# A change to a kernel

A Trainium2 kernel in raw Bass. Each change is traced through the code before it is run; then its result is given, and at the end why.

## The inputs

From the reference program:

~~~python
kernel_name = 'mk_dlrm_tower_d1_rec_r8_a4c6dd'
~~~

The reference program's inputs, by name, type and shape:

~~~text
dense_ctx: float32 [2048, 16]
ids: int32 [2048, 16]
tbl_0: float32 [1000, 16]
tbl_1: float32 [1250, 16]
tbl_2: float32 [125000, 16]
tbl_3: float32 [12500, 16]
tbl_4: float32 [1250, 16]
tbl_5: float32 [1250, 16]
tbl_6: float32 [12500, 16]
tbl_7: float32 [125000, 16]
tbl_8: float32 [12500, 16]
tbl_9: float32 [1000, 16]
tbl_10: float32 [125000, 16]
tbl_11: float32 [12500, 16]
tbl_12: float32 [12500, 16]
tbl_13: float32 [125000, 16]
tbl_14: float32 [125000, 16]
tbl_15: float32 [1000, 16]
r_x0: float32 [2048, 39, 16]
W_top1: float32 [272, 512]
b_top1: float32 [512]
W_top2: float32 [512, 256]
b_top2: float32 [256]
W_top3: float32 [256, 1]
L0_rec_w: float32 [16, 16, 16]
L0_rec_alpha: float32 [624, 16]
L0_rec_hv: float32 [16, 16, 1]
~~~

## The kernel

This version passes the check below.

~~~python
import concourse.bass as bass
from concourse import mybir
from contextlib import ExitStack
F32 = mybir.dt.float32
BF16 = mybir.dt.bfloat16
I32 = mybir.dt.int32
F16 = mybir.dt.float16
ALU = mybir.AluOpType
ACT = mybir.ActivationFunctionType
AX = mybir.AxisListType
P = 128
B = 2048
NT, D = 16, 16
NE = NT * D
F, H, K = 39, 16, 16
NW = 8
N1, N2 = 512, 256
SUB = 2
W = SUB * P
STEPS = B // W
LOOPS = (STEPS - 2) // 2
NXR, NSC = 5, 2
NOH = 6
QUADS = H // 4
PB = 5 * QUADS
HALF = PB // 2
X3 = 3 * F
VOCAB = [1000, 1250, 125000, 12500, 1250, 1250, 12500, 125000, 12500, 1000, 125000, 12500, 12500, 125000, 125000, 1000]
DENSE_PAIRS = [(0, 1), (9, 15)]
DENSE = [t for pair in DENSE_PAIRS for t in pair]
NPAIR, NDENSE = len(DENSE_PAIRS), len(DENSE)
GATHERED = [14, 2, 3, 4, 5, 6, 7, 8, 10, 11, 12, 13]
E_WINDOWS = [[14, 2, 3, 4, 5, 6, 13], [6, 7, 8, 10, 11, 12, 13]]
E_WINDOW_OF = [0, 1, 0]
A_COLS = D * 6
B_COL = GATHERED.index(6) * D
NG = len(GATHERED) * D
VP = 125
CHUNKS = {t: VOCAB[t] // VP for t in DENSE}
CHUNK0 = {t: sum(CHUNKS[v] for v in DENSE[:n]) for n, t in enumerate(DENSE)}
NCH = sum(CHUNKS.values())
NA = 5
WINDOW = [min((NE * f) // F, NE - NW) for f in range(F)]
def meets(tables):
    return [c for c in range(3) if any((WINDOW[f] + i) // D in tables for f in range(16 * c, min(16 * c + 16, F)) for i in range(NW))]
assert sorted(GATHERED + DENSE) == list(range(NT))
assert all(t in E_WINDOWS[E_WINDOW_OF[c]] for t in GATHERED for c in meets([t]))
OH_TERMS = [(c, n) for c in range(3) for n in range(NPAIR) if c in meets(DENSE_PAIRS[n])]
NOT = len(OH_TERMS)
C_ID, C_SE, C_BD, C_ROW = 0, P, 4 * P, 4 * P + K
C_END = C_ROW + NCH
B_SX, B_SO, B_ID = 0, 3 * P, (3 + NOT) * P
B_END = B_ID + P
DG, DD = 4, 4
V_W, V_HV, V_B1 = 0, DD * H, DD * H + DD
V_B2, V_W3 = V_B1 + N1 // P, V_B1 + N1 // P + N2 // P
V_END = V_W3 + N2 // P
def interaction_tower(nc, T, out):
    with ExitStack() as ctx:
        def sb(name, shape, dt=F32):
            return ctx.enter_context(nc.sbuf_tensor(name, shape, dt))
        def sem(name):
            return ctx.enter_context(nc.semaphore(name))
        const = sb("const", [P, C_END])
        ident = const[:, C_ID:C_ID + P]
        sel_e = const[:, C_SE:C_SE + 3 * P].rearrange("p (c r) -> p c r", c=3)
        bd_mask = const[:, C_BD:C_BD + K]
        vocab_row = const[:, C_ROW:C_ROW + NCH]
        const_b = sb("const_b", [P, B_END], BF16)
        sel_x = const_b[:, B_SX:B_SX + 3 * P].rearrange("p (c r) -> p c r", c=3)
        ident_b = const_b[:, B_ID:B_ID + P]
        sel_o = const_b[:, B_SO:B_SO + NOT * P].rearrange("p (t r) -> p t r", t=NOT)
        sel_a = sb("sel_a", [P, NA, DG, DD * 64], BF16)
        small = sb("small", [P, NA + NCH, D])
        small_rest = sb("small_rest", [P, NA + NCH, D])
        small_parts = sb("small_parts", [P, NA + NCH, 4, D], BF16)
        idx_flat = sb("idx_flat", [P, NDENSE * B // P], I32)
        idx_flat16 = sb("idx_flat16", [P, NDENSE * B // P], F16)
        idx = sb("idx", [VP, NDENSE, B], F16)
        onehot = [sb(f"onehot{n}", [VP, B], BF16) for n in range(NOH)]
        oh_t = sb("oh_t", [P, NPAIR, B], BF16)
        oh_now = sb("oh_now", [P, NPAIR, W], BF16)
        al_t = sb("al_t", [P, 3, DD, P])
        vectors = sb("vectors", [P, V_END])
        w_t = vectors[:, V_W:V_W + DD * H].rearrange("p (d h) -> p d h", d=DD)
        hv_t = vectors[:, V_HV:V_HV + DD]
        b1 = vectors[:, V_B1:V_B1 + N1 // P]
        b2 = vectors[:, V_B2:V_B2 + N2 // P]
        w3 = vectors[:, V_W3:V_W3 + N2 // P]
        w_diag = sb("w_diag", [P, DD, H * K])
        c01 = sb("c01", [P, 2, H, 32])
        c2 = sb("c2", [P, H // 2, 32])
        w1 = sb("w1", [P, 2, N1])
        w1d = sb("w1d", [64, N1])
        w2 = sb("w2", [P, N1 // P, N2])
        ids = [sb(f"ids{u}", [P, SUB, NT], I32) for u in range(2)]
        x_in = [sb(f"x_in{u}", [P, SUB, F * H]) for u in range(2)]
        e_nat = [sb(f"e_nat{u}", [P, SUB, NG + D]) for u in range(2)]
        x_parts = sb("x_parts", [P, SUB, H, X3], BF16)
        x_part = [x_parts[:, :, :, n * F:(n + 1) * F] for n in range(3)]
        x_rest = sb("x_rest", [P, SUB, H, F])
        x_t = [sb(f"x_t{u}", [X3, H, W], BF16) for u in range(2)]
        e_t = sb("e_t", [P, 2, W])
        dense_all = sb("dense_all", [64, B])
        dense_t = sb("dense_t", [64, W])
        e_rep = [sb(f"e_rep{u}", [P, 3, W]) for u in range(2)]
        prod = sb("prod", [P, PB, 2 * W])
        z = sb("z", [P, 2, W])
        h1 = sb("h1", [P, N1 // P, W])
        h2 = sb("h2", [P, N2 // P, W])
        y = sb("y", [P, B // P])
        y_t = sb("y_t", [B // P, P])
        xr = [ctx.enter_context(nc.psum_tensor(f"xr{k}", [P, 512], F32)) for k in range(NXR)]
        sc = [ctx.enter_context(nc.psum_tensor(f"sc{k}", [P, 512], F32)) for k in range(NSC)]
        zp = ctx.enter_context(nc.psum_tensor("zp", [P, 512], F32))
        AL_BANK = (zp, xr[4], sc[0])
        C_BANK = (zp[:, 0:256], zp[:, 256:512], xr[4][:, 0:256])
        const_in, vectors_in, mlp_in = sem("const_in"), sem("vectors_in"), sem("mlp_in")
        ids_in = [sem(f"ids_in{u}") for u in range(2)]
        x_loaded = [sem(f"x_loaded{u}") for u in range(2)]
        gathered = [sem(f"gathered{u}") for u in range(2)]
        e_read = [sem(f"e_read{u}") for u in range(2)]
        y_out = sem("y_out")
        yt_mm, yt_ready = sem("yt_mm"), sem("yt_ready")
        y_turn = sem("y_turn")
        turn = sem("turn")
        small_in, idx_in, idx_cast, idx_out = (sem(n) for n in ("small_in", "idx_in", "idx_cast", "idx_out"))
        idx_all = [sem(f"idx_all{n}") for n in range(NDENSE)]
        const_b_in, sel_a_in = sem("const_b_in"), sem("sel_a_in")
        small_hi, small_left, small_mid, small_lo = (sem(n) for n in ("small_hi", "small_left", "small_mid", "small_lo"))
        oh_ready = [sem(f"oh_ready{n}") for n in range(NOH)]
        oh_read = [sem(f"oh_read{n}") for n in range(NOH)]
        oh_kept = sem("oh_kept")
        oh_now_ready = sem("oh_now_ready")
        dense_ready = sem("dense_ready")
        zeroed = sem("zeroed")
        diag_ready = sem("diag_ready")
        al_mm, al_ready = sem("al_mm"), sem("al_ready")
        c_mm, c_ready = sem("c_mm"), sem("c_ready")
        hi_done, rest_done, mid_done, lo_done = sem("hi_done"), sem("rest_done"), sem("mid_done"), sem("lo_done")
        sc_full = [sem(f"sc_full{k}") for k in range(NSC)]
        sc_free = [sem(f"sc_free{k}") for k in range(NSC)]
        xr_full = [sem(f"xr_full{k}") for k in range(NXR)]
        mult = [sem(f"mult{k}") for k in range(NXR)]
        contracted = [sem(f"contracted{a}") for a in range(2)]
        z_ready = sem("z_ready")
        ONE = 1
        MLP_USES = ["a0", "a1", "b0", "b1", "y"]
        NEXT_USES = ["x0", "x1", "x2", "x3", "eT", "e01", "e2"]
        MIXED = ["a0", "a1", "b0", "x0", "x1", "x2", "b1", "x3", "eT", "y", "e01", "e2"]
        ORDER = {"pro": NEXT_USES, "first": MIXED, "mid": MIXED, "last": MLP_USES, "end": MLP_USES}
        PER_STEP = len(MIXED)
        assert PER_STEP % NSC == 0 and PB % NXR == 0 and sorted(MIXED) == sorted(MLP_USES + NEXT_USES)
        PER_XR = PB // NXR
        USES0 = len(NEXT_USES)
        AT = {"pro": 0, "first": USES0, "mid": USES0, "last": USES0 + PER_STEP * (STEPS - 1),
              "end": USES0 + PER_STEP * (STEPS - 1) + len(MLP_USES)}
        def scratch(name, phase, s):
            n = AT[phase] + ORDER[phase].index(name)
            return n % NSC, n // NSC + (PER_STEP // NSC * s if phase == "mid" else 0)
        OH_ORDER = [(t, c) for pair in DENSE_PAIRS for c in range(max(CHUNKS[t] for t in pair)) for t in pair if c < CHUNKS[t]]
        x_dram = T["r_x0"].rearrange("(s j p) f h -> p s j (f h)", p=P, j=SUB)
        ids_dram = T["ids"].rearrange("(s j p) t -> p s j t", p=P, j=SUB)
        idx_dram = nc.dram_tensor("idx16", [NDENSE, B], F16, kind="Internal").ap()
        block = ctx.enter_context(nc.Block())
        @block.sync
        def _(sp):
            def load_ids(s, u):
                sp.dma_start(ids[u][:], ids_dram[:, bass.ds(s, 1)].rearrange("p o j t -> p (o j) t")).then_inc(ids_in[u], 16)
            def load_x(s, u):
                sp.dma_start(x_in[u][:], x_dram[:, bass.ds(s, 1)].rearrange("p o j c -> p (o j) c")).then_inc(x_loaded[u], 16)
            sp.dma_start(idx_flat[:], T["small_ids"].rearrange("t (a n) -> (t a) n", a=P // NDENSE)).then_inc(idx_in, 16)
            load_ids(0, 0)
            sp.dma_start(small[:], T["alpha_and_tables"]).then_inc(small_in, 16)
            sp.dma_start(const[:], T["const"]).then_inc(const_in, 16)
            load_x(0, 0)
            sp.wait_ge(idx_cast, 1)
            sp.dma_start(idx_dram.rearrange("t (a n) -> (t a) n", a=P // NDENSE), idx_flat16[:]).then_inc(idx_out, 16)
            sp.dma_start(const_b[:], T["const_b"]).then_inc(const_b_in, 16)
            sp.wait_ge(idx_out, 16)
            for n in range(NDENSE):
                sp.dma_start(idx[:, n, :], idx_dram[n:n + 1, :].to_broadcast([VP, B])).then_inc(idx_all[n], 16)
            sp.dma_start(vectors[:], T["vectors"]).then_inc(vectors_in, 16)
            sp.dma_start(sel_a[:].rearrange("p m g r -> p (m g r)"), T["sel_a"]).then_inc(sel_a_in, 16)
            load_ids(1, 1)
            load_x(1, 1)
            sp.dma_start(w1[:], T["W_top1_z"]).then_inc(mlp_in, 16)
            sp.dma_start(w2[:], T["W_top2"].rearrange("(c p) n -> p c n", p=P)).then_inc(mlp_in, 16)
            sp.dma_start(w1d[:], T["W_top1_dense"]).then_inc(mlp_in, 16)
            sp.dma_start(dense_all[:], T["dense_ctx_t"]).then_inc(mlp_in, 16)
            def ahead(i, u):
                s = 2 * i + u
                sp.wait_ge(gathered[u], 16 * SUB * len(GATHERED) * (i + 1))
                load_ids(s + 2, u)
                sp.wait_ge(rest_done, s + 1)
                load_x(s + 2, u)
            with sp.Fori(0, STEPS // 2 - 1) as i:
                ahead(i, 0)
                ahead(i, 1)
        MLP = 16 * 4
        @block.gpsimd
        def _(pool):
            with pool.Fori(0, STEPS // 2) as i:
                for u in range(2):
                    pool.wait_ge(ids_in[u], 16 * i + 16)
                    pool.wait_ge(e_read[u], i + ONE)
                    pool.sem_inc(turn, 1)
                    for j in range(SUB):
                        for n, t in enumerate(GATHERED):
                            nc.gpsimd.indirect_dma_start(
                                e_nat[u][:, j, n * D:(n + 1) * D], None, T[f"tbl_{t}"],
                                bass.IndirectOffsetOnAxis(ap=ids[u][:, j, t:t + 1], axis=0)).then_inc(gathered[u], 16)
        @block.scalar
        def _(act):
            def hi(i, u):
                act.wait_ge(x_loaded[u], 16 * i + 16)
                nc.scalar.activation(x_part[0], x_in[u][:].rearrange("p j (f h) -> p j h f", h=H),
                                     ACT.Copy).then_inc(hi_done, 1)
            def mid(s):
                act.wait_ge(rest_done, s + 1)
                nc.scalar.activation(x_part[1], x_rest[:], ACT.Copy).then_inc(mid_done, 1)
            act.sem_inc(z_ready, ONE)
            act.wait_ge(small_in, 16)
            act.wait_ge(zeroed, 3)
            nc.scalar.activation(small_parts[:, :, 0, :], small[:], ACT.Copy).then_inc(small_hi, 1)
            act.wait_ge(small_left, 1)
            nc.scalar.activation(small_parts[:, :, 1, :], small_rest[:], ACT.Copy).then_inc(small_mid, 1)
            hi(0, 0)
            mid(0)
            def copy_al():
                for c in range(2):
                    act.wait_ge(al_mm, c + 1)
                    nc.scalar.activation(al_t[:, c], AL_BANK[c][:].rearrange("p (d r) -> p d r", d=DD), ACT.Copy).then_inc(al_ready, 1)
                act.wait_ge(al_mm, 3)
                al2 = AL_BANK[2][:, 0:DD * 64].rearrange("p (d r) -> p d r", d=DD)
                for half in range(2):
                    nc.scalar.activation(al_t[:, 2, :, 64 * half:64 * half + 64], al2, ACT.Copy).then_inc(al_ready, 1)
            def copy_c():
                act.wait_ge(c_mm, 3)
                act.wait_ge(zeroed, 5)
                for c in range(3):
                    c_ps = C_BANK[c].rearrange("p (q a k) -> p q a k", a=2, k=K)
                    for a in range(2):
                        if c < 2:
                            dst = c01[:, c].rearrange("p (q a) k -> p q a k", a=2)[:, :, a, 16 * a:16 * a + 16]
                            src = c_ps[:, :, a, :]
                        else:
                            dst = c2[64 * a:64 * a + 64, :, 16 * a:16 * a + 16]
                            src = c_ps[64 * a:64 * a + 64, :, a, :]
                        nc.scalar.activation(dst, src, ACT.Copy).then_inc(c_ready, 1)
            def keep(n, banks):
                last = max(k for k in range(NCH) if OH_ORDER[k][0] in DENSE_PAIRS[n])
                act.wait_ge(oh_read[last % NOH], last // NOH + 1)
                for g in banks:
                    nc.scalar.activation(oh_t[:, n, g * 512:(g + 1) * 512], xr[g][:], ACT.Copy).then_inc(oh_kept, 1)
            def dense_slice(s):
                nc.scalar.activation(dense_t[:], dense_all[:, bass.ts(s, W)], ACT.Copy).then_inc(dense_ready, 1)
            def oh_slice(s):
                nc.scalar.activation(oh_now[:], oh_t[:, :, bass.ts(s, W)], ACT.Copy).then_inc(oh_now_ready, 1)
            def empty(name, phase, s, u):
                k, before = scratch(name, phase, s)
                bank, free, m = sc[k], sc_free[k], int(name[1]) if name[0] in "abx" else 0
                act.wait_ge(sc_full[k], before + 1)
                if name == "eT":
                    act.sem_inc(e_read[u], 1)
                    nc.scalar.activation(e_t[:], bank[:].rearrange("p (a n) -> p a n", a=2), ACT.Copy).then_inc(free, 1)
                elif name == "e01":
                    nc.scalar.activation(e_rep[u][:, 0:2, :], bank[:].rearrange("p (a n) -> p a n", a=2), ACT.Copy).then_inc(free, 1)
                elif name == "e2":
                    nc.scalar.activation(e_rep[u][:, 2, :], bank[:, 0:W], ACT.Copy).then_inc(free, 1)
                elif name[0] == "x":
                    nc.scalar.activation(x_t[u][:, 4 * m:4 * m + 4, :], bank[0:X3, :].bitcast(BF16).rearrange("p (h n) -> p h n", h=4),
                                         ACT.Copy).then_inc(free, 1)
                elif name[0] == "a":
                    nc.scalar.activation(h1[:, 2 * m, :], bank[:, 0:W], ACT.Relu, bias=b1[:, 2 * m:2 * m + 1])
                    nc.scalar.activation(h1[:, 2 * m + 1, :], bank[:, W:2 * W], ACT.Relu, bias=b1[:, 2 * m + 1:2 * m + 2]).then_inc(free, 1)
                elif name[0] == "b":
                    nc.scalar.activation(h2[:, m, :], bank[:, 0:W], ACT.Relu, bias=b2[:, m:m + 1]).then_inc(free, 1)
                else:
                    act.sem_inc(y_turn, 1)
                    done = {"mid": s - 1, "last": STEPS - 2, "end": STEPS - 1}[phase]
                    nc.scalar.activation(y[:, bass.ts(done, SUB)], bank[:, 0:SUB], ACT.Copy).then_inc(free, 1)
            def step(i, s, u, phase):
                if phase != "last":
                    hi(i, 1 - u)
                for name in ORDER[phase]:
                    if name == "a1" and phase != "last":
                        mid(s + 1)
                    if name == "y":
                        act.wait_ge(contracted[1], s + 1 + ONE)
                        nc.scalar.activation(z[:], zp[:].rearrange("p (a n) -> p a n", a=2), ACT.Copy).then_inc(z_ready, 1)
                    if name == "e01":
                        act.wait_ge(mult[(PB - 1) % NXR], PER_XR * s + ONE)
                    if phase == "first" and name in MLP_USES:
                        k, before = scratch(name, phase, s)
                        act.wait_ge(sc_full[k], before + 1)
                        act.sem_inc(sc_free[k], 1)
                    else:
                        empty(name, phase, s, 1 - u)
                    if name == "a1":
                        dense_slice(s)
                        if phase != "last":
                            oh_slice(s + 1)
            for name in NEXT_USES[:4]:
                empty(name, "pro", 0, 0)
            copy_al()
            keep(0, range(4))
            copy_c()
            nc.scalar.activation(oh_now[:, 0, :], oh_t[:, 0, 0:W], ACT.Copy)
            empty("eT", "pro", 0, 0)
            act.wait_ge(oh_read[(NCH - 1) % NOH], (NCH - 1) // NOH + 1)
            nc.scalar.activation(oh_now[:, 1, :], xr[0][:, 0:W], ACT.Copy).then_inc(oh_now_ready, 1)
            keep(1, range(1))
            act.wait_ge(mlp_in, MLP)
            for name in ("e01", "e2"):
                empty(name, "pro", 0, 0)
            step(0, 0, 0, "first")
            with act.Fori(0, LOOPS) as i:
                step(i + 1, 2 * i + 1, 1, "mid")
                step(i + 1, 2 * i + 2, 0, "mid")
            step(0, STEPS - 1, 1, "last")
            for name in ORDER["end"]:
                empty(name, "end", 0, 0)
            act.wait_ge(yt_mm, 1)
            nc.scalar.activation(y_t[:], zp[0:B // P, 0:P], ACT.Copy).then_inc(yt_ready, 1)
            act.wait_ge(yt_ready, 1)
            act.dma_start(out.rearrange("(c p) o -> c (p o)", p=P), y_t[:]).then_inc(y_out, 16)
            act.wait_ge(y_out, 16)
        @block.vector
        def _(dve):
            def rest(i, u, s):
                dve.wait_ge(hi_done, s + 1)
                dve.wait_ge(x_loaded[u], 16 * i + 16)
                nc.vector.tensor_tensor(x_rest[:], x_in[u][:].rearrange("p j (f h) -> p j h f", h=H),
                                        x_part[0], ALU.subtract).then_inc(rest_done, 1)
            def low(u, s):
                dve.wait_ge(mid_done, s + 1)
                nc.vector.tensor_tensor(x_part[2], x_rest[:], x_part[1],
                                        ALU.subtract).then_inc(lo_done, 1)
            def diagonal():
                dve.wait_ge(vectors_in, 16)
                for dd in range(DD):
                    nc.vector.scalar_tensor_tensor(
                        out=w_diag[:, dd].rearrange("p (h k) -> p h k", k=K),
                        in0=w_t[:, dd].rearrange("p (h o) -> p h o", o=1).to_broadcast([P, H, K]), scalar=hv_t[:, dd:dd + 1],
                        in1=bd_mask.rearrange("p (o k) -> p o k", o=1).to_broadcast([P, H, K]), op0=ALU.mult, op1=ALU.mult).then_inc(diag_ready, 1)
            for k in range(NXR):
                dve.sem_inc(mult[k], ONE)
            nc.vector.memset(small_parts[:, :, 3, :], 0.0).then_inc(zeroed, 1)
            for u in range(2):
                nc.vector.memset(e_nat[u][:, :, NG:], 0.0).then_inc(zeroed, 1)
            dve.wait_ge(idx_in, 16)
            nc.vector.tensor_copy(idx_flat16[:], idx_flat[:]).then_inc(idx_cast, 1)
            nc.vector.memset(c01[:], 0.0).then_inc(zeroed, 1)
            nc.vector.memset(c2[:], 0.0).then_inc(zeroed, 1)
            dve.wait_ge(small_hi, 1)
            nc.vector.tensor_tensor(small_rest[:], small[:], small_parts[:, :, 0, :], ALU.subtract).then_inc(small_left, 1)
            dve.wait_ge(small_mid, 1)
            nc.vector.tensor_tensor(small_parts[:, :, 2, :], small_rest[:], small_parts[:, :, 1, :], ALU.subtract).then_inc(small_lo, 1)
            rest(0, 0, 0)
            dve.wait_ge(const_in, 16)
            for n, (t, c) in enumerate(OH_ORDER):
                if c == 0:
                    dve.wait_ge(idx_all[DENSE.index(t)], 16)
                if n >= NOH:
                    dve.wait_ge(oh_read[n % NOH], n // NOH)
                row = CHUNK0[t] + c
                nc.vector.tensor_scalar(onehot[n % NOH][:], idx[:, DENSE.index(t), :], vocab_row[0:VP, row:row + 1], None,
                                        ALU.is_equal).then_inc(oh_ready[n % NOH], 1)
                if n == 1:
                    low(0, 0)
                if n == 9:
                    diagonal()
            dve.wait_ge(oh_read[(NCH - 1) % NOH], (NCH - 1) // NOH + 1)
            for g in range(1, 4):
                nc.vector.tensor_copy(oh_t[:, NPAIR - 1, g * 512:(g + 1) * 512], xr[g][:]).then_inc(oh_kept, 1)
            def step(i, s, u, phase):
                for name in ("e01", "e2"):
                    k, before = scratch(name, "pro", 0) if phase == "first" else scratch(name, "mid", s - 1)
                    dve.wait_ge(sc_free[k], before + 1)
                for b in range(PB):
                    k, q = b % NXR, b // NXR
                    c = (b % 5) // 2
                    dve.wait_ge(xr_full[k], PER_XR * s + q + 1)
                    if b % HALF == 0:
                        dve.wait_ge(contracted[b // HALF], s + ONE)
                    nc.vector.tensor_tensor(prod[:, b, :].rearrange("p (a n) -> p a n", a=2),
                                            xr[k][:].rearrange("p (a n) -> p a n", a=2),
                                            e_rep[u][:, c:c + 1, :].to_broadcast([P, 2, W]), ALU.mult).then_inc(mult[k], 1)
                    if b == 4 and phase != "last":
                        rest(i, 1 - u, s + 1)
                    if b == 9 and phase != "last":
                        low(1 - u, s + 1)
            step(0, 0, 0, "first")
            with dve.Fori(0, LOOPS) as i:
                step(i + 1, 2 * i + 1, 1, "mid")
                step(i + 1, 2 * i + 2, 0, "mid")
            step(0, STEPS - 1, 1, "last")
        @block.tensor
        def _(pe):
            def fill(name, phase, s):
                k, before = scratch(name, phase, s)
                if not (phase == "pro" and before == 0):
                    pe.wait_ge(sc_free[k], before)
                return sc[k], sc_full[k]
            def emptied(name, phase, s):
                k, before = scratch(name, phase, s)
                pe.wait_ge(sc_free[k], before + 1)
            def transpose_x(g, phase, s):
                bank, full = fill(f"x{g}", phase, s)
                for h in range(4):
                    for j in range(SUB):
                        ins = nc.tensor.transpose(bank[0:X3, :].bitcast(BF16)[:, (h * SUB + j) * P:(h * SUB + j + 1) * P],
                                                  x_parts[:, j, 4 * g + h], ident_b)
                ins.then_inc(full, 1)
            def transpose_e(phase, s, u, count):
                pe.wait_ge(gathered[u], 16 * SUB * len(GATHERED) * count)
                bank, full = fill("eT", phase, s)
                for j in range(SUB):
                    first, second = bank[:, j * P:(j + 1) * P], bank[:, (SUB + j) * P:(SUB + j + 1) * P]
                    nc.tensor.transpose(first[0:A_COLS], e_nat[u][:, j, 0:A_COLS], ident)
                    nc.tensor.matmul(first[A_COLS:P], e_nat[u][:, j, NG - D:NG + D], ident, start=True, stop=True)
                    ins = nc.tensor.transpose(second, e_nat[u][:, j, B_COL:B_COL + P], ident)
                ins.then_inc(full, 1)
            def spread_e(phase, s):
                emptied("eT", phase, s)
                for name, chunks in (("e01", (0, 1)), ("e2", (2,))):
                    bank, full = fill(name, phase, s)
                    for c in chunks:
                        terms = [(sel_e[:, c, :], e_t[:, E_WINDOW_OF[c], :])]
                        terms += [(sel_o[:, n, :], oh_now[:, a, :]) for n, (cc, a) in enumerate(OH_TERMS) if cc == c]
                        for n, (sel, e) in enumerate(terms):
                            if c == 0 and n == 1:
                                pe.wait_ge(oh_now_ready, {"pro": 1, "first": 2, "mid": s + 2}[phase])
                            ins = nc.tensor.matmul(bank[:, (c % 2) * W:(c % 2 + 1) * W], sel, e, start=n == 0, stop=n == len(terms) - 1)
                    ins.then_inc(full, 1)
            def spread_x(b, s, u, phase):
                k, q = b % NXR, b // NXR
                if b % 5 == 0:
                    emptied(f"x{b // 5}", *(("pro", 0) if phase == "first" else ("mid", s - 1)))
                pe.wait_ge(mult[k], PER_XR * s + q + ONE)
                h0, r = 4 * (b // 5), b % 5
                if r < 4:
                    h = h0 + 2 * (r % 2)
                    ins = nc.tensor.matmul(xr[k][:], sel_x[0:X3, r // 2, :], x_t[u][0:X3, h:h + 2, :], start=True, stop=True)
                else:
                    for hh in range(2):
                        ins = nc.tensor.matmul(xr[k][64 * hh:64 * hh + 64, :], sel_x[0:X3, 2, 0:64],
                                               x_t[u][0:X3, h0 + hh:h0 + 4:2, :], start=True, stop=True)
                ins.then_inc(xr_full[k], 1)
            def contract(half, s):
                for b in range(HALF * half + HALF - NXR, HALF * half + HALF):
                    pe.wait_ge(mult[b % NXR], PER_XR * s + b // NXR + 1 + ONE)
                if half == 0:
                    pe.wait_ge(z_ready, s + ONE)
                for m in range(5):
                    for q in range(4):
                        base, pp = 5 * (2 * half + q // 2), q % 2
                        pair = 4 * half + q
                        if m < 4:
                            c, a = m // 2, m % 2
                            lhs = c01[:, c, 2 * pair + a, :]
                            rhs = prod[:, base + 2 * c + pp, a * W:(a + 1) * W]
                        else:
                            lhs, rhs = c2[:, pair, :], prod[:, base + 4, pp * W:(pp + 1) * W]
                        ins = nc.tensor.matmul(zp[32 * q:32 * q + 32, half * W:(half + 1) * W], lhs, rhs,
                                               start=m == 0, stop=m == 4)
                ins.then_inc(contracted[half], 1)
            def first_layer(phase, s, done):
                banks = [fill(f"a{g}", phase, s) for g in range(2)]
                pe.wait_ge(dense_ready, done + 1)
                for mm in range(2):
                    part = slice(mm * W, (mm + 1) * W)
                    for g in range(2):
                        nc.tensor.matmul(banks[g][0][:, part], w1d[32 * g:32 * g + 32, (2 * g + mm) * P:(2 * g + mm + 1) * P],
                                         dense_t[32 * g:32 * g + 32, :], start=True, stop=False)
                    if mm == 0:
                        pe.wait_ge(z_ready, done + 1 + ONE)
                    for g in range(2):
                        for a in range(2):
                            ins = nc.tensor.matmul(banks[g][0][:, part], w1[:, a, (2 * g + mm) * P:(2 * g + mm + 1) * P], z[:, a, :],
                                                   start=False, stop=a == 1)
                        if mm == 1:
                            ins.then_inc(banks[g][1], 1)
            def second_layer(m, phase, s):
                bank, full = fill(f"b{m}", phase, s)
                for c in range(N1 // P):
                    if c % 2 == 0:
                        emptied(f"a{c // 2}", phase, s)
                    ins = nc.tensor.matmul(bank[:, 0:W], w2[:, c, m * P:(m + 1) * P], h1[:, c, :], start=c == 0, stop=c == N1 // P - 1)
                ins.then_inc(full, 1)
            def third_layer(phase, s):
                bank, full = fill("y", phase, s)
                emptied("b1", phase, s)
                for j in range(SUB):
                    for c in range(N2 // P):
                        ins = nc.tensor.matmul(bank[:, j:j + 1], h2[:, c, j * P:(j + 1) * P], w3[:, c:c + 1], start=c == 0, stop=c == N2 // P - 1)
                ins.then_inc(full, 1)
            for a in range(2):
                pe.sem_inc(e_read[a], ONE)
                pe.sem_inc(contracted[a], ONE)
            def sum_alpha(m):
                c, half = m // 2, m % 2
                rows = min(P, F * 16 - m * P)
                for g in range(DG):
                    dst = AL_BANK[c][32 * g:32 * g + 32, 0:DD * (P if c < 2 else 64)].rearrange("p (d r) -> p d r", d=DD)
                    for part in range(3):
                        ins = nc.tensor.matmul(dst[:, :, 64 * half:64 * half + 64],
                                               small_parts[0:rows, m, part:part + 2, :].rearrange("p a k -> p (a k)"),
                                               sel_a[0:rows, m, g].rearrange("p (d r) -> p d r", d=DD), start=part == 0, stop=part == 2)
                if half == 1 or m == NA - 1:
                    ins.then_inc(al_mm, 1)
            def sum_c(c):
                for dd in range(DD):
                    ins = nc.tensor.matmul(C_BANK[c], al_t[:, c, dd, :], w_diag[:, dd, :], start=dd == 0, stop=dd == DD - 1)
                ins.then_inc(c_mm, 1)
            def lookup(n0, n1):
                for n in range(n0, n1):
                    t, c = OH_ORDER[n]
                    pair = DENSE.index(t) // 2
                    side = DENSE.index(t) % 2
                    pe.wait_ge(oh_ready[n % NOH], n // NOH + 1)
                    if pair > 0 and c == 0:
                        pe.wait_ge(oh_kept, 4 * pair)
                    for g in range(4):
                        ins = nc.tensor.matmul(xr[g][64 * side:64 * side + 64, :], small_parts[0:VP, NA + CHUNK0[t] + c].rearrange("p a d -> p (a d)"),
                                               onehot[n % NOH][:, g * 512:(g + 1) * 512], start=c == 0, stop=c == CHUNKS[t] - 1)
                    ins.then_inc(oh_read[n % NOH], 1)
            pe.wait_ge(zeroed, 5)
            pe.wait_ge(small_lo, 1)
            at_x, at_al, at_c, at_e = {3: 0, 4: 1, 5: 2, 6: 3}, {8: 0, 9: 1, 10: 2, 11: 3, 12: 4}, {20: 0, 22: 1, 24: 2}, 26
            assert CHUNKS[DENSE[0]] + CHUNKS[DENSE[1]] <= min(at_c)
            for n in range(NCH):
                lookup(n, n + 1)
                if n in at_x:
                    if at_x[n] == 0:
                        pe.wait_ge(const_b_in, 16)
                        pe.wait_ge(lo_done, 1)
                    transpose_x(at_x[n], "pro", 0)
                if n in at_al:
                    if at_al[n] == 0:
                        pe.wait_ge(sel_a_in, 16)
                    if at_al[n] == NA - 1:
                        emptied("x2", "pro", 0)
                    sum_alpha(at_al[n])
                if n in at_c:
                    if at_c[n] == 0:
                        pe.wait_ge(al_ready, 4)
                        pe.wait_ge(diag_ready, DD)
                    sum_c(at_c[n])
                if n == at_e:
                    pe.wait_ge(const_in, 16)
                    transpose_e("pro", 0, 0, 1)
            spread_e("pro", 0)
            pe.wait_ge(oh_kept, 4 * NPAIR)
            pe.wait_ge(c_ready, 6)
            pe.wait_ge(mlp_in, MLP)
            def step(i, s, u, phase):
                after = {4: ["a"], 9: ["b0"], 14: ["C0", "x0"], 15: ["x1"], 17: ["x2", "b1"], 18: ["x3"],
                         19: ["eT", "C1", "y", "e"]}
                for b in range(PB):
                    spread_x(b, s, u, phase)
                    for piece in after.get(b, []):
                        if piece[0] == "C":
                            contract(int(piece[1]), s)
                        elif piece in MLP_USES + ["a"]:
                            if phase == "first":
                                for use in ["a0", "a1"] if piece == "a" else [piece]:
                                    _, full = fill(use, phase, s)
                                    pe.sem_inc(full, 1)
                            elif piece == "a":
                                first_layer(phase, s, s - 1)
                            elif piece == "y":
                                third_layer(phase, s)
                            else:
                                second_layer(int(piece[1]), phase, s)
                        elif phase == "last":
                            continue
                        elif piece[0] == "x":
                            pe.wait_ge(lo_done, s + 2)
                            transpose_x(int(piece[1]), phase, s)
                        elif piece == "eT":
                            transpose_e(phase, s, 1 - u, i + 1)
                        else:
                            spread_e(phase, s)
            step(0, 0, 0, "first")
            with pe.Fori(0, LOOPS) as i:
                step(i + 1, 2 * i + 1, 1, "mid")
                step(i + 1, 2 * i + 2, 0, "mid")
            step(0, STEPS - 1, 1, "last")
            first_layer("end", 0, STEPS - 1)
            for m in range(2):
                second_layer(m, "end", 0)
            third_layer("end", 0)
            emptied("y", "end", 0)
            nc.tensor.transpose(zp[0:B // P, 0:P], y[:], ident).then_inc(yt_mm, 1)
def shape_constants():
    import numpy as np
    con, conb = np.zeros((P, C_END), np.float32), np.zeros((P, B_END), np.float32)
    sel = np.zeros((P, NA, DG, DD, 64), np.float32)
    con[:, C_ID:C_ID + P] = np.eye(P)
    conb[:, B_ID:B_ID + P] = np.eye(P)
    for f in range(F):
        c = f // 16
        for row0 in ([8 * (f - 16 * c)] if c < 2 else [8 * (f - 32), 64 + 8 * (f - 32)]):
            for i in range(NW):
                row, at = row0 + i, WINDOW[f] + i
                t, d = at // D, at % D
                for part in range(3):
                    conb[part * F + f, B_SX + c * P + row] = 1
                if t in DENSE:
                    n = OH_TERMS.index((c, DENSE.index(t) // 2))
                    for part in range(3):
                        conb[64 * (DENSE.index(t) % 2) + D * part + d, B_SO + n * P + row] = 1
                else:
                    rows = E_WINDOWS[E_WINDOW_OF[c]]
                    con[rows.index(t) * D + d, C_SE + c * P + row] = 1
        m, f8 = f // 8, f % 8
        for i in range(NW):
            for j in range(16):
                for d in range(D):
                    if (256 * f + 16 * j + d) // F == WINDOW[f] + i:
                        sel[16 * f8 + j, m, d // DD, d % DD, 8 * f8 + i] = 1
    for g in range(DG):
        for k in range(K):
            con[32 * g + k, C_BD + k] = 1
    for t in DENSE:
        for c in range(CHUNKS[t]):
            con[:VP, C_ROW + CHUNK0[t] + c] = np.arange(VP) * CHUNKS[t] + c
    return con, conb.astype(mybir.dt.np(BF16)), sel.reshape(P, -1).astype(mybir.dt.np(BF16))
def laid_out(inputs):
    import numpy as np
    a = {name: np.asarray(v) for name, v in inputs.items()}
    small = np.zeros((P, NA + NCH, D), np.float32)
    alpha = a["L0_rec_alpha"]
    for m in range(NA):
        rows = alpha[m * P:(m + 1) * P]
        small[:len(rows), m] = rows
    for t in DENSE:
        small[:VP, NA + CHUNK0[t]:NA + CHUNK0[t] + CHUNKS[t]] = a[f"tbl_{t}"].reshape(VP, CHUNKS[t], D)
    vectors = np.zeros((P, V_END), np.float32)
    for g in range(DG):
        cols = slice(DD * g, DD * g + DD)
        vectors[32 * g:32 * g + K, V_W:V_W + DD * H] = a["L0_rec_w"][:, :, cols].transpose(0, 2, 1).reshape(K, DD * H)
        vectors[32 * g:32 * g + K, V_HV:V_HV + DD] = a["L0_rec_hv"][:, cols, 0]
    for at, name in ((V_B1, "b_top1"), (V_B2, "b_top2"), (V_W3, "W_top3")):
        cols = a[name].reshape(-1, P).T
        vectors[:, at:at + cols.shape[1]] = cols
    w1 = a["W_top1"][0:NE].reshape(K, 2, H // 2, N1).transpose(2, 0, 1, 3).reshape(P, 2, N1)
    dense, w1_dense = np.zeros((2, 32, B), np.float32), np.zeros((2, 32, N1), np.float32)
    dense[:, :D], w1_dense[:, :D] = a["dense_ctx"].T, a["W_top1"][NE:NE + D]
    return {"alpha_and_tables": small, "vectors": vectors, "W_top1_z": w1, "dense_ctx_t": dense.reshape(64, B),
            "W_top1_dense": w1_dense.reshape(64, N1),
            "small_ids": a["ids"][:, DENSE].T}
def kernel(**inputs):
    import numpy as _np
    import concourse.bacc as _bacc
    from concourse.bass_utils import run_bass_kernel_spmd as _run
    nc = _bacc.Bacc("TRN2", target_bir_lowering=False, num_devices=1)
    arrays, T = {}, {}
    const, const_b, sel_a = shape_constants()
    inputs = {**inputs, **laid_out(inputs), "const": const, "const_b": const_b, "sel_a": sel_a}
    for name in inputs:
        a = _np.ascontiguousarray(inputs[name])
        arrays[f"in_{name}_dram"] = a
        T[name] = nc.dram_tensor(f"in_{name}_dram", a.shape, mybir.dt.from_np(a.dtype), kind="ExternalInput").ap()
    out = nc.dram_tensor("out_0_dram", (B, 1), F32, kind="ExternalOutput").ap()
    interaction_tower(nc, T, out)
    r = _run(nc, [arrays], core_ids=[0])
    return r.results[0]["out_0_dram"]
~~~

## The check

Each version is built for the chip and then run in the instruction-level simulator with its race detector on. The run must end, and the outputs must be finite and agree with the reference within bounds. A version can fail by a data race, a semaphore race, a deadlock, NaN or inf, wrong values, a read of memory that it has not written, or a refusal by the build. The simulator fills memory that was never written with NaN and refuses most reads of bytes that still belong to an earlier tile. The race detector takes semaphore waits and drains, with what follows from them, as order. Queue order serves between TensorE's matmuls and transposes, except in the row-tile case below; on another engine it does not order a compute instruction's write after an earlier compute instruction's read, whatever the distance. It also counts as data races, when nothing orders them, two engines on one PSUM bank and 32-partition quadrant, reads included; two matmuls from different row tiles of one tiling mode into one bank and quadrant; and two Pool instructions in which different Q7 cores both read or both write the same 16 partitions, the cores being counted from each operand's start partition. A wait on an engine's compute instruction covers its earlier compute instructions. Most reads of SBUF or PSUM bytes last written under another tensor's name are refused, padding included.

## Change 1, to the kernel above

~~~diff
--- before.py
+++ after.py
@@ -20,7 +20,7 @@
 STEPS = B // W
 LOOPS = (STEPS - 2) // 2
 NXR, NSC = 5, 2
-NOH = 6
+NOH = 10
 QUADS = H // 4
 PB = 5 * QUADS
 HALF = PB // 2
@@ -77,7 +77,6 @@
         idx_flat = sb("idx_flat", [P, NDENSE * B // P], I32)
         idx_flat16 = sb("idx_flat16", [P, NDENSE * B // P], F16)
         idx = sb("idx", [VP, NDENSE, B], F16)
-        onehot = [sb(f"onehot{n}", [VP, B], BF16) for n in range(NOH)]
         oh_t = sb("oh_t", [P, NPAIR, B], BF16)
         oh_now = sb("oh_now", [P, NPAIR, W], BF16)
         al_t = sb("al_t", [P, 3, DD, P])
@@ -91,7 +90,7 @@
         c01 = sb("c01", [P, 2, H, 32])
         c2 = sb("c2", [P, H // 2, 32])
         w1 = sb("w1", [P, 2, N1])
-        w1d = sb("w1d", [64, N1])
+        w1d = sb("w1d", [D, N1])
         w2 = sb("w2", [P, N1 // P, N2])
         ids = [sb(f"ids{u}", [P, SUB, NT], I32) for u in range(2)]
         x_in = [sb(f"x_in{u}", [P, SUB, F * H]) for u in range(2)]
@@ -101,10 +100,11 @@
         x_rest = sb("x_rest", [P, SUB, H, F])
         x_t = [sb(f"x_t{u}", [X3, H, W], BF16) for u in range(2)]
         e_t = sb("e_t", [P, 2, W])
-        dense_all = sb("dense_all", [64, B])
-        dense_t = sb("dense_t", [64, W])
+        dense_all = sb("dense_all", [D, B])
+        dense_t = sb("dense_t", [D, W])
         e_rep = [sb(f"e_rep{u}", [P, 3, W]) for u in range(2)]
         prod = sb("prod", [P, PB, 2 * W])
+        onehot = [prod[0:VP, 2 * n:2 * n + 2, :].rearrange("p a n -> p (a n)").bitcast(BF16) for n in range(NOH)]
         z = sb("z", [P, 2, W])
         h1 = sb("h1", [P, N1 // P, W])
         h2 = sb("h2", [P, N2 // P, W])
@@ -173,20 +173,24 @@
             load_ids(0, 0)
             sp.dma_start(small[:], T["alpha_and_tables"]).then_inc(small_in, 16)
             sp.dma_start(const[:], T["const"]).then_inc(const_in, 16)
-            load_x(0, 0)
             sp.wait_ge(idx_cast, 1)
             sp.dma_start(idx_dram.rearrange("t (a n) -> (t a) n", a=P // NDENSE), idx_flat16[:]).then_inc(idx_out, 16)
+            load_x(0, 0)
             sp.dma_start(const_b[:], T["const_b"]).then_inc(const_b_in, 16)
             sp.wait_ge(idx_out, 16)
-            for n in range(NDENSE):
+            def load_idx(n):
                 sp.dma_start(idx[:, n, :], idx_dram[n:n + 1, :].to_broadcast([VP, B])).then_inc(idx_all[n], 16)
+            load_idx(0)
+            load_idx(1)
             sp.dma_start(vectors[:], T["vectors"]).then_inc(vectors_in, 16)
             sp.dma_start(sel_a[:].rearrange("p m g r -> p (m g r)"), T["sel_a"]).then_inc(sel_a_in, 16)
+            load_idx(2)
+            load_idx(3)
             load_ids(1, 1)
             load_x(1, 1)
             sp.dma_start(w1[:], T["W_top1_z"]).then_inc(mlp_in, 16)
             sp.dma_start(w2[:], T["W_top2"].rearrange("(c p) n -> p c n", p=P)).then_inc(mlp_in, 16)
-            sp.dma_start(w1d[:], T["W_top1_dense"]).then_inc(mlp_in, 16)
+            sp.dma_start(w1d[:], T["W_top1"][NE:NE + D]).then_inc(mlp_in, 16)
             sp.dma_start(dense_all[:], T["dense_ctx_t"]).then_inc(mlp_in, 16)
             def ahead(i, u):
                 s = 2 * i + u
@@ -306,6 +310,7 @@
             copy_al()
             keep(0, range(4))
             copy_c()
+            act.wait_ge(oh_kept, 4)
             nc.scalar.activation(oh_now[:, 0, :], oh_t[:, 0, 0:W], ACT.Copy)
             empty("eT", "pro", 0, 0)
             act.wait_ge(oh_read[(NCH - 1) % NOH], (NCH - 1) // NOH + 1)
@@ -365,7 +370,7 @@
                 if n >= NOH:
                     dve.wait_ge(oh_read[n % NOH], n // NOH)
                 row = CHUNK0[t] + c
-                nc.vector.tensor_scalar(onehot[n % NOH][:], idx[:, DENSE.index(t), :], vocab_row[0:VP, row:row + 1], None,
+                nc.vector.tensor_scalar(onehot[n % NOH], idx[:, DENSE.index(t), :], vocab_row[0:VP, row:row + 1], None,
                                         ALU.is_equal).then_inc(oh_ready[n % NOH], 1)
                 if n == 1:
                     low(0, 0)
@@ -466,22 +471,17 @@
                         ins = nc.tensor.matmul(zp[32 * q:32 * q + 32, half * W:(half + 1) * W], lhs, rhs,
                                                start=m == 0, stop=m == 4)
                 ins.then_inc(contracted[half], 1)
-            def first_layer(phase, s, done):
-                banks = [fill(f"a{g}", phase, s) for g in range(2)]
+            def first_layer(g, phase, s, done):
+                bank, full = fill(f"a{g}", phase, s)
                 pe.wait_ge(dense_ready, done + 1)
                 for mm in range(2):
-                    part = slice(mm * W, (mm + 1) * W)
-                    for g in range(2):
-                        nc.tensor.matmul(banks[g][0][:, part], w1d[32 * g:32 * g + 32, (2 * g + mm) * P:(2 * g + mm + 1) * P],
-                                         dense_t[32 * g:32 * g + 32, :], start=True, stop=False)
+                    part, cols = slice(mm * W, (mm + 1) * W), slice((2 * g + mm) * P, (2 * g + mm + 1) * P)
+                    nc.tensor.matmul(bank[:, part], w1d[:, cols], dense_t[:], start=True, stop=False)
                     if mm == 0:
                         pe.wait_ge(z_ready, done + 1 + ONE)
-                    for g in range(2):
-                        for a in range(2):
-                            ins = nc.tensor.matmul(banks[g][0][:, part], w1[:, a, (2 * g + mm) * P:(2 * g + mm + 1) * P], z[:, a, :],
-                                                   start=False, stop=a == 1)
-                        if mm == 1:
-                            ins.then_inc(banks[g][1], 1)
+                    for a in range(2):
+                        ins = nc.tensor.matmul(bank[:, part], w1[:, a, cols], z[:, a, :], start=False, stop=a == 1)
+                ins.then_inc(full, 1)
             def second_layer(m, phase, s):
                 bank, full = fill(f"b{m}", phase, s)
                 for c in range(N1 // P):
@@ -528,8 +528,7 @@
                     ins.then_inc(oh_read[n % NOH], 1)
             pe.wait_ge(zeroed, 5)
             pe.wait_ge(small_lo, 1)
-            at_x, at_al, at_c, at_e = {3: 0, 4: 1, 5: 2, 6: 3}, {8: 0, 9: 1, 10: 2, 11: 3, 12: 4}, {20: 0, 22: 1, 24: 2}, 26
-            assert CHUNKS[DENSE[0]] + CHUNKS[DENSE[1]] <= min(at_c)
+            at_x, at_al, at_c, at_e = {2: 0, 3: 1, 4: 2, 5: 3}, {6: 0, 7: 1, 8: 2, 9: 3, 10: 4}, {13: 0, 15: 1, 17: 2}, 26
             for n in range(NCH):
                 lookup(n, n + 1)
                 if n in at_x:
@@ -556,20 +555,19 @@
             pe.wait_ge(c_ready, 6)
             pe.wait_ge(mlp_in, MLP)
             def step(i, s, u, phase):
-                after = {4: ["a"], 9: ["b0"], 14: ["C0", "x0"], 15: ["x1"], 17: ["x2", "b1"], 18: ["x3"],
+                after = {4: ["a0"], 8: ["a1"], 9: ["b0"], 14: ["C0", "x0"], 15: ["x1"], 17: ["x2", "b1"], 18: ["x3"],
                          19: ["eT", "C1", "y", "e"]}
                 for b in range(PB):
                     spread_x(b, s, u, phase)
                     for piece in after.get(b, []):
                         if piece[0] == "C":
                             contract(int(piece[1]), s)
-                        elif piece in MLP_USES + ["a"]:
+                        elif piece in MLP_USES:
                             if phase == "first":
-                                for use in ["a0", "a1"] if piece == "a" else [piece]:
-                                    _, full = fill(use, phase, s)
-                                    pe.sem_inc(full, 1)
-                            elif piece == "a":
-                                first_layer(phase, s, s - 1)
+                                _, full = fill(piece, phase, s)
+                                pe.sem_inc(full, 1)
+                            elif piece[0] == "a":
+                                first_layer(int(piece[1]), phase, s, s - 1)
                             elif piece == "y":
                                 third_layer(phase, s)
                             else:
@@ -588,7 +586,8 @@
                 step(i + 1, 2 * i + 1, 1, "mid")
                 step(i + 1, 2 * i + 2, 0, "mid")
             step(0, STEPS - 1, 1, "last")
-            first_layer("end", 0, STEPS - 1)
+            for m in range(2):
+                first_layer(m, "end", 0, STEPS - 1)
             for m in range(2):
                 second_layer(m, "end", 0)
             third_layer("end", 0)
@@ -647,10 +646,7 @@
         cols = a[name].reshape(-1, P).T
         vectors[:, at:at + cols.shape[1]] = cols
     w1 = a["W_top1"][0:NE].reshape(K, 2, H // 2, N1).transpose(2, 0, 1, 3).reshape(P, 2, N1)
-    dense, w1_dense = np.zeros((2, 32, B), np.float32), np.zeros((2, 32, N1), np.float32)
-    dense[:, :D], w1_dense[:, :D] = a["dense_ctx"].T, a["W_top1"][NE:NE + D]
-    return {"alpha_and_tables": small, "vectors": vectors, "W_top1_z": w1, "dense_ctx_t": dense.reshape(64, B),
-            "W_top1_dense": w1_dense.reshape(64, N1),
+    return {"alpha_and_tables": small, "vectors": vectors, "W_top1_z": w1, "dense_ctx_t": a["dense_ctx"].T,
             "small_ids": a["ids"][:, DENSE].T}
 def kernel(**inputs):
     import numpy as _np
~~~

### Trace

1. The hunks in diff order.
- `NOH` goes 6 -> 10, so there are ten slots and ten `oh_ready`/`oh_read` pairs.
- The `onehot` tensors go; `onehot[n]` becomes a BF16 view of `prod[0:VP, 2n:2n+2, :]`.
- `w1d`, `dense_all` and `dense_t` go from 64 to 16 partitions.
- SP: `load_x(0, 0)` moves behind the `idx_dram` store, index loads 2 and 3 move behind `sel_a`, and `w1d` loads from `T["W_top1"][NE:NE + D]`.
- ACT: a new `act.wait_ge(oh_kept, 4)` before the first `oh_now` copy.
- DVE: `onehot[n % NOH]` without `[:]`.
- PE: `first_layer` takes one bank `g`; the `at_x`, `at_al` and `at_c` positions move earlier and the assert goes; `after` has "a0" at 4 and "a1" at 8; the end phase calls `first_layer` twice.
- Host: the padded dense arrays go, and `dense_ctx_t` is `a["dense_ctx"].T`.

2. Shape of the view. `prod` is [128, 20, 512] fp32. Slot n takes rows 2n and 2n+1, contiguous, 1024 fp32 = 4096 bytes = 2048 bf16 = B. Slot 9 takes rows 18 and 19, the last of PB = 20. The slices `g*512:(g+1)*512` stay inside 2048. Both writer and reader go through the name `prod`, on partitions 0..124. The shapes close. SBUF use drops by six tensors of 4096 bytes per partition.

3. Ring of ten. CHUNKS for tables 0, 1, 9, 15 are 8, 10, 8, 8, so NCH = 34; pair 0 is n = 0..17 and pair 1 is n = 18..33. At n = 0 there is no wait on `oh_read`, and PE waits `oh_ready[0] >= 1`. At n = 10 DVE waits `oh_read[0] >= 1`, and PE waits `oh_ready[0] >= 2`. At n = 33, slot 3, DVE waits `oh_read[3] >= 3`, given by n = 3, 13, 23. The final waits are `oh_read[3] >= 4`, exactly reached by n = 33. Each second write of a slot is therefore behind the PE read of the first.

4. Can ACT's wait in `keep(0, ...)` be met wrongly? last = 17, so it is `oh_read[7] >= 2`, from n = 7 and 17. The third increment is n = 27, behind `lookup(18)`, which waits `oh_kept >= 4`, which ACT gives only after this wait. No ambiguity.

5. Does the real `prod` data collide with one-hots still being read? DVE executes `dve.wait_ge(oh_read[(NCH - 1) % NOH], (NCH - 1) // NOH + 1)` before its `oh_t` copies and before `step(0, ...)`. That is the last lookup's completion, and a wait on a PE instruction covers the earlier ones. DVE's earlier writes of the slots precede those PE reads through `oh_ready`. `contract` waits on `mult` for b = 5..9 and later 15..19, so it reads products on all 128 partitions, including 125..127, which only the products write. Closed.

6. What did the deleted assert protect? Before, `sum_c` ran at n >= 20, after `lookup(18)` had waited for `oh_kept >= 4`. ACT's `c_mm >= 3` therefore also showed that ACT's own four `keep(0)` writes had landed before `oh_now[:, 0, :]` reads `oh_t[:, 0, 0:W]`. Now `sum_c(2)` is at n = 17 and that chain is gone. The added `act.wait_ge(oh_kept, 4)` stands just before that copy and supplies it. Could DVE increments fill the 4? DVE's three come after lookup 33, which follows PE's wait at n = 18 for all four ACT increments. The value is 4 from ACT alone, so neither a data nor a semaphore race follows.

7. PSUM banks with the new positions. x0..x3 run at n = 2..5 in sc0, sc1, sc0, sc1; x2 waits `sc_free[0] >= 1`. `sum_alpha(0..3)` at n = 6..9 fill zp and xr4. `sum_alpha(4)` at n = 10 writes sc0 after `emptied("x2")`, `sc_free[0] >= 2`. ACT copies all three with `al_ready` reaching 1+1+2 = 4. PE waits for 4 at n = 13 before `sum_c(0)` overwrites zp, and n = 17 writes xr4. Lookups use only xr0..xr3. ACT's `copy_c` waits `c_mm >= 3`; PE's first later write of zp or xr4 waits `c_ready >= 6`. eT at n = 26 goes into sc0, after the `al_ready` wait. `C_BANK[1]`'s start clears bits in zp only; the Trainium skill on PSUM says data stays, and group 0 is already complete. Closed.

8. Prologue cycles. PE at n = 2 waits `lo_done >= 1`; DVE runs `low(0, 0)` after one-hot 1 and needs `mid_done` from ACT, which needs `rest_done` from before the loop. PE at n = 13 waits `diag_ready >= 4`; `diagonal()` follows one-hot 9 and needs only `vectors`, while one-hots 0..9 need no PE read. ACT passes `copy_al` before `keep(0)` waits on lookup 17, so `al_ready` does not hang on 17. PE then reaches `c_mm` 3 and waits at 18 for `oh_kept`, given before `copy_c`. No cycle.

9. SP reordering. `load_x(0, 0)` now follows `idx_cast`, which DVE gives before `rest(0, 0, 0)`; `idx_cast` needs only `idx_in`. ACT's `hi` and DVE's `rest` still wait on `x_loaded[0]`. `idx_all[2]` and `[3]` keep their own semaphores, waited on at c == 0 of tables 9 and 15. The loads read back from `idx_dram` still stand behind `idx_out >= 16`. Closed.

10. `first_layer` by halves. For s = 1, a0 is sc1 and a1 is sc0; `fill` and `full` counts come from `scratch`, whose order a0, a1, b0 matches `after`. In each bank mm = 0 runs start with K = 16, then two K = 128 adds, stop; then mm = 1. The second start clears bits only after group 0 is closed. Per bank the dense matmul is the only narrow row tile, at row 0, and the K = 128 ones are of the full mode, so no two row tiles of one mode meet. Operands start at partition 0 with equal K of 16.

11. Is `dense_t` overwritten before the later a1 read? `dense_slice(s)` runs on ACT after `empty("a1")`, which waits for a1's `full`, on the last matmul; all `dense_t` reads precede it. `dense_ready >= done + 1` was given in the previous step; the end phase needs 8 and steps 0..7 give 8. `z` is rewritten after `contracted[1]`, later than both halves. `h1[:, 0:2]` is rewritten after a0's `full`, behind the previous step's b0 and b1 reads.

12. Does delaying a1 to b = 8 make a cycle? ACT goes a0, `mid(s + 1)`, a1. `mid` needs `rest` on DVE after b = 4; xr_full for b = 4 was issued before a0. PE's b = 5..8 need DVE's products 0..3, and b = 9 needs product 4, followed by `rest`, which needs only ACT's `hi`. DVE's `low` at b = 9 needs `mid`, which ACT reaches after a0 alone. PE's b0 waits for a1 emptied, reachable by then. In the first phase the `sem_inc` forms keep the same order. No cycle.

13. Data. `W_top1[256:272]` is [16, 512] and `dense_ctx.T` is [16, 2048], which the old code placed in rows 0..15 of each copy; the other rows of each copy were zeros. `mlp_in` still gets four times 16 = `MLP`. `kernel` makes the transpose contiguous. Values are the same.

14. Weighing. No fault was found. The riskiest new accesses are the one-hots living in `prod`, closed by DVE's wait on `oh_read[3] >= 4`, and ACT's read of `oh_t`, closed by the new wait on `oh_kept`. The forecast is a pass, with the leftover risk in a subtle order of the prologue.

Verdict before the run: it passes the check (chance of passing: 90 in 100).

### Result

The version passed the check.

## Why change 1 passed

A near version failed with a data race:

~~~text
RaceCondition: Single-core race (core 0)
READ(oh_t) without proper synchronization with prior op WRITE(oh_t) which is Activation instruction #13, but this READ is only synchronized with Activation instructions through #12.
Prior Instruction I-309 : ACT Activation wait:S[oh_read7]>=2 out=[dt.bfloat16@oh_t_set:[[4096, 128], [1, 512]]] in=[dt.float32@xr0_set:[[512, 128], [1, 512]], 0, 1, 0] func=ActivationFunctionType.Copy  update:S[oh_kept]++1
Current Instruction I-321 : ACT Activation out=[dt.bfloat16@oh_now_set:[[512, 128], [1, 256]]] in=[dt.bfloat16@oh_t_set:[[4096, 128], [1, 256]], 0, 1, 0] func=ActivationFunctionType.Copy 
~~~

From that version to this one:

~~~diff
--- before.py
+++ after.py
@@ -311,4 +311,5 @@
             keep(0, range(4))
             copy_c()
+            act.wait_ge(oh_kept, 4)
             nc.scalar.activation(oh_now[:, 0, :], oh_t[:, 0, 0:W], ACT.Copy)
             empty("eT", "pro", 0, 0)
~~~

The place that could most easily break is ACT's read of `oh_t[:, 0, 0:W]` into `oh_now`, just after ACT itself wrote `oh_t` in `keep(0, range(4))`.

In the kernel before the change, `sum_c` ran from n = 20. PE had by then passed `pe.wait_ge(oh_kept, 4 * pair)` at n = 18, so ACT's `act.wait_ge(c_mm, 3)` in `copy_c` also covered the four keeps. Now `sum_c(2)` runs at n = 17, ahead of that wait. The newest ACT increment PE has waited for is `al_ready` at 4.

The near version lacks only `act.wait_ge(oh_kept, 4)`. Its message names the first keep, I-309 (`update:S[oh_kept]++1`), as Activation instruction #13 and finds the read I-321 synchronized only through #12. Counting ACT's instructions gives two `small_parts` copies, `hi`, `mid`, x0 to x3 and four `copy_al` copies, which is twelve, so #12 is the last `al_ready`.

The added wait supplies the order. DVE's three `oh_kept` increments cannot stand in for ACT's, because they follow lookup 33, which follows PE's wait for 4. The rule that one engine's queue does not order this read after its write comes from the message. The Trainium skill's Vector engine page reports stale same-engine reads on trn2 between two consecutive Vector instructions, and for a ScalarE accumulator output that the next instruction uses. It adds that one intervening Vector instruction removes the stale read, so it does not show that this read, with nine activations between the first keep and it, would be stale on the chip.

The trace in hindsight. The forecast was right. Step 6 decided it: it found the chain through `c_mm` gone and the new wait in its place, which the near version's message confirms.

Two supporting statements are false. Step 8 says `diagonal()` "needs only `vectors`"; it also reads `bd_mask`, part of `const`, covered by `dve.wait_ge(const_in, 16)` before the loop. Step 12 says `rest` "needs only ACT's `hi`"; it also waits `x_loaded[u]`, which `hi` waits for too. Neither upsets the conclusion.

The pass settles in the simulator the doubts over one-hots held in `prod`, the earlier PSUM uses, the split `first_layer` and possible cycles. No step rested on left-out lines.

To carry over. When work on another engine is moved earlier, check which same-engine write-then-read pairs were ordered only through that work's semaphore. Recount how far the remaining chain reaches, here Activation instruction #12 against a write at #13.
